# Two-bank softmax exponentials per step, with score, fill and V banks of PSUM reassigned and score/exp semaphores recounted per step

A Trainium2 kernel in raw Bass, reviewed for correctness before it was run.

## The reference

~~~python
import numpy as np
import jax
import jax.numpy as jnp
def _softmax(x, axis=-1):
    return jax.nn.softmax(x, axis=axis)
def _gelu(x):
    return jax.nn.gelu(x, approximate=True)
def _silu(x):
    return jax.nn.silu(x)
def _sigmoid(x):
    return jax.nn.sigmoid(x)
def _layernorm(x, axis=-1, eps=1e-5):
    m = jnp.mean(x, axis=axis, keepdims=True)
    v = jnp.var(x, axis=axis, keepdims=True)
    return (x - m) / jnp.sqrt(v + eps)
def _scatter_add(tgt, idx, src, axis=0):
    return tgt.at[idx].add(src)
def _segment_sum(src, seg, n):
    return jax.ops.segment_sum(src, seg, n)
kernel_name = 'mk_conv_seq_d1_conv_nhwc512_a6ee92'
def setup_inputs(seed: int = 0):
    np.random.seed(seed)
    _w = jnp.asarray
    def _rec_inputs():
        import jax
        import jax.numpy as jnp
        _gk = jax.random.key(seed)
        x = 7.22e-05 + 1 * jax.random.normal(jax.random.fold_in(_gk, 1), (16, 32, 32, 512), jnp.float32)
        return x
    x = _rec_inputs()
    def _L0_conv_setup():
        import jax, jax.numpy as jnp
        import numpy as np
        N_HEADS = 8
        D_HEAD = 64
        SCALE = D_HEAD ** (-0.5)
        key = jax.random.key(seed)
        k1, k2, k3 = jax.random.split(key, 3)
        B, H, W, C = (16, 32, 32, 512)
        ft = jax.random.normal(k1, (B, H, W, C), dtype=jnp.float32)
        w_qkv = jax.random.normal(k2, (C, N_HEADS * D_HEAD * 3), dtype=jnp.float32) * C ** (-0.5)
        b_qkv = jnp.zeros((N_HEADS * D_HEAD * 3,), dtype=jnp.float32)
        w_out = jax.random.normal(k3, (N_HEADS * D_HEAD, C), dtype=jnp.float32) * (N_HEADS * D_HEAD) ** (-0.5)
        b_out = jnp.zeros((C,), dtype=jnp.float32)
        return {'ft': ft, 'w_qkv': w_qkv, 'b_qkv': b_qkv, 'w_out': w_out, 'b_out': b_out}
    _L0_conv_all = _L0_conv_setup()
    _L0_conv_in = {k: v for k, v in _L0_conv_all.items() if k in ('w_qkv', 'b_qkv', 'w_out', 'b_out', )}
    del _L0_conv_all
    return {
        "x": x,
        "L0_conv_w_qkv": _L0_conv_in["w_qkv"],
        "L0_conv_b_qkv": _L0_conv_in["b_qkv"],
        "L0_conv_w_out": _L0_conv_in["w_out"],
        "L0_conv_b_out": _L0_conv_in["b_out"],
    }
def reference(x, L0_conv_w_qkv, L0_conv_b_qkv, L0_conv_w_out, L0_conv_b_out):
    import jax
    import jax.numpy as jnp
    def _L0_conv_ref(ft, w_qkv, b_qkv, w_out, b_out):
        import jax, jax.numpy as jnp
        import numpy as np
        N_HEADS = 8
        D_HEAD = 64
        SCALE = D_HEAD ** (-0.5)
        B, H, W, C = ft.shape
        N = H * W
        x = ft.reshape(B, N, C)
        qkv = x @ w_qkv + b_qkv
        qkv = qkv.reshape(B, N, N_HEADS, 3 * D_HEAD)
        q, k, v = jnp.split(qkv, 3, axis=-1)
        attn = jnp.einsum('bxhd,byhd->bxyh', q, k) * SCALE
        attn = jax.nn.softmax(attn, axis=2)
        res = jnp.einsum('bxyh,byhd->bxhd', attn, v)
        res = res.reshape(B, N, N_HEADS * D_HEAD)
        res = res @ w_out + b_out
        res = res + x
        return res.reshape(B, H, W, C)
    def _gn(v, G=32, eps=1e-5):
        B_, H_, W_, C_ = v.shape
        g = v.reshape(B_, H_, W_, G, C_ // G)
        m = jnp.mean(g, axis=(1, 2, 4), keepdims=True)
        s = jnp.var(g, axis=(1, 2, 4), keepdims=True)
        return ((g - m) / jnp.sqrt(s + eps)).reshape(v.shape)
    def _ln_c(v, eps=1e-6):
        m = jnp.mean(v, axis=-1, keepdims=True)
        s = jnp.var(v, axis=-1, keepdims=True)
        return (v - m) / jnp.sqrt(s + eps)
    def _ln_t(v, eps=1e-5):
        m = jnp.mean(v, axis=-1, keepdims=True)
        s = jnp.var(v, axis=-1, keepdims=True)
        return (v - m) / jnp.sqrt(s + eps)
    def _to_tokens(v):
        B_, H_, W_, C_ = v.shape
        return v.reshape(B_, H_ * W_, C_)
    def _from_tokens(t, like):
        return t.reshape(like.shape)
    x = _L0_conv_ref(x, L0_conv_w_qkv, L0_conv_b_qkv, L0_conv_w_out, L0_conv_b_out)
    return x
_drawn_inputs = setup_inputs
def setup_inputs(seed=0):
    import zlib
    import numpy as np
    out = dict(_drawn_inputs(seed))
    spreads = {'L0_conv_b_qkv': (0.0, 0.1), 'L0_conv_b_out': (0.0, 0.1)}
    factors = {}
    for name, (base, spread) in spreads.items():
        noise = np.random.default_rng([zlib.crc32(name.encode()), seed]).standard_normal(out[name].shape)
        drawn = base * np.exp(spread * noise) if base else spread * noise
        out[name] = jnp.asarray(drawn.astype(out[name].dtype))
    for name, factor in factors.items():
        out[name] = (out[name] * factor).astype(out[name].dtype)
    return out
~~~

## The kernel before

This version passed the check below.

~~~python
import math
from contextlib import ExitStack
import concourse.bass as bass
from concourse import mybir
P = 128
BATCH, HEIGHT, WIDTH, CH = 16, 32, 32, 512
TOKENS = HEIGHT * WIDTH
HEADS, DIM = 8, 64
SCALE = DIM ** -0.5
PROB_BIAS = 8 * math.log(2)
QKV = 3 * DIM
TOKEN_TILES = TOKENS // P
CH_TILES = CH // P
HALF = 512
HALVES = TOKENS // HALF
Q_TILES = HALF // P
UNITS = HEADS * HALVES
STEPS_PER_UNIT = 4
STEPS = UNITS * STEPS_PER_UNIT
KEYS_PER_STEP = TOKENS // STEPS_PER_UNIT // P
X_SLOTS, Y_SLOTS, P_SLOTS = 4, 4, 3
SCORE_BANKS = (0, 1, 2, 7)
PV_BANK = 6
V_WIDTH = 2 * DIM + 2
PV_W = DIM + 1
FIRST_SLOT = -5
LAST_SLOT = STEPS + 1
MAX_TILES = (((0, 1), (2,)), ((3, 4), ()), ((5, 6), (7,)), ((), ()))
MAX_TILES_OF_UNIT = {0: (((0, 1), ()), ((2, 3), ()), ((4, 5), ()), ((6, 7), ())),
                     1: (((0, 1), ()), ((2, 3), ()), ((4, 5), (6,)), ((7,), ()))}
def max_tiles_of_slot(s, late=False):
    unit, slot = divmod(s + 5, STEPS_PER_UNIT)
    if not 0 <= unit < UNITS:
        return []
    tiles = MAX_TILES_OF_UNIT.get(unit, MAX_TILES)
    return [("row_max", unit, n // 2, n % 2) for n in tiles[slot][late]]
def shift_unit_of_slot(s):
    unit, rest = divmod(s + 2, Q_TILES)
    return unit if rest == 0 and 0 <= unit < UNITS else None
TERMS = 3 * CH_TILES
QK_PARTS = ({-5: (0, 1), -4: (1, 4), -3: (4, 8), -2: (8, TERMS)}, {0: (0, 6), 1: (6, TERMS)})
V_OF_SLOT = {-5: (4,), -4: (5,), -3: (6,), -2: (7,)}
def fills_of_slot(s):
    parts = [(("v", t), 0, TERMS) for t in V_OF_SLOT.get(s, ())]
    for h in range(1, HEADS):
        begin = 8 * (h - 1)
        for half in range(2):
            if s - begin in QK_PARTS[half]:
                parts.append((("qk", h, half), *QK_PARTS[half][s - begin]))
    tail = {STEPS - 2: (("o_transpose", 0), ("o_transpose", 1)),
            STEPS - 1: (("project", 0), ("o_transpose", 2)),
            STEPS: (("project", 1), ("o_transpose", 3), ("project", 2))}
    return parts + [(w, 0, TERMS) for w in tail.get(s, ())]
def completed_in_slot(s):
    return [w for w, _, last in fills_of_slot(s) if last == TERMS]
def is_first_half(w):
    return w[0] == "qk" and w[2] == 0
def consumed_in_slot(s):
    return ([w for w in completed_in_slot(s - 1) if is_first_half(w)]
            + [w for w in completed_in_slot(s) if not is_first_half(w)])
def high_parts_in_slot(s):
    parts = [(w, "k") for w in completed_in_slot(s - 1) if is_first_half(w)]
    for w in completed_in_slot(s):
        parts.append((w, "q" if is_first_half(w) else "qk"))
    return parts
def named(*names):
    kinds = {"T": ("x_transpose",), "V": ("v",), "Q": ("qk", 0)}
    return [(*kinds[name[0]], int(name[1])) for name in names]
BEFORE = named("T0", "T1", "T2", "T3", "V0", "T4", "T5", "Q0", "T6", "T7", "V1", "V2", "Q1", "V3")
AFTER = [("o_transpose", 4), ("project", 3), ("o_transpose", 5), ("project", 4), ("o_transpose", 6),
         ("project", 5), ("o_transpose", 7), ("project", 6), ("project", 7)]
SLOTS = range(FIRST_SLOT, LAST_SLOT + 1)
MAX_ORDER = []
for _s in SLOTS:
    MAX_ORDER += max_tiles_of_slot(_s) + max_tiles_of_slot(_s, late=True)
    if shift_unit_of_slot(_s) is not None:
        MAX_ORDER.append(("shift", shift_unit_of_slot(_s)))
MAX_AT = {w: n for n, w in enumerate(MAX_ORDER)}
MAXES = len(MAX_ORDER)
FILL_ORDER = BEFORE + [w for _s in SLOTS for w, _, last in fills_of_slot(_s) if last == TERMS] + AFTER
FILL_AT = {w: n for n, w in enumerate(FILL_ORDER)}
FILLS = len(FILL_ORDER)
assert FILL_ORDER == BEFORE + [w for _s in SLOTS for w in consumed_in_slot(_s)] + AFTER
HI_ORDER = [w for w in FILL_ORDER if w[0] != "project"]
HI_AT = {w: n for n, w in enumerate(HI_ORDER)}
HIS = len(HI_ORDER)
def fill_banks():
    banks, after = {}, 0
    for n, w in enumerate(FILL_ORDER):
        if w[0] in ("o_transpose", "project"):
            banks[w] = (3, 4, 5)[after % 3]
            after += 1
        elif w[0] == "qk" and w[1] > 0:
            banks[w] = 3
        elif w in BEFORE:
            banks[w] = (6, 7, 0, 1, 2, 3)[n % 6]
        else:
            banks[w] = 6 + w[1] % 2
    return banks
FILL_BANK = fill_banks()
def last_in_bank(w):
    before = [u for u in FILL_ORDER[:FILL_AT[w]] if FILL_BANK[u] == FILL_BANK[w]]
    return before[-1] if before else None
POOL_STEPS = (0, 2, 3, 4, 6, 7)
LAST_UNIT_POOL_STEPS = (STEPS - 4, STEPS - 2)
def on_pool(s):
    if s >= STEPS - STEPS_PER_UNIT:
        return s in LAST_UNIT_POOL_STEPS
    return s % (HALVES * STEPS_PER_UNIT) in POOL_STEPS
def low_parts(s):
    return sum(on_pool(t) == on_pool(s) for t in range(s + 1))
LOW_PARTS = {who: sum(on_pool(t) == who for t in range(STEPS)) for who in (False, True)}
def signals(batch, per_batch, n):
    return batch * per_batch + n
def signals_led(batch, per_batch, n):
    return batch * per_batch + n + 1
def attention_block(nc: bass.Bass, x, w_qkv, b_qkv, w_out, b_out, out):
    f32, f32r, f16 = mybir.dt.float32, mybir.dt.float32r, mybir.dt.float16
    ALU, ACT, AX = mybir.AluOpType, mybir.ActivationFunctionType, mybir.AxisListType
    assert MAXES % 2 == 0
    x_tok = x.rearrange("b h w c -> b (h w) c")
    out_tok = out.rearrange("b h w c -> b (h w) c")
    with ExitStack() as ctx:
        def sb(name, shape, dt):
            return ctx.enter_context(nc.sbuf_tensor(name, shape, dt))
        def sem(name):
            return ctx.enter_context(nc.semaphore(name))
        wqkv_hi = sb("wqkv_hi", [P, CH_TILES, HEADS * QKV], f32r)
        wqkv_lo = sb("wqkv_lo", [P, CH_TILES, HEADS * QKV], f32r)
        wout_hi = sb("wout_hi", [P, CH_TILES, CH], f32r)
        wout_lo = sb("wout_lo", [P, CH_TILES, CH], f32r)
        xT_hi = sb("xT_hi", [P, CH_TILES, TOKENS], f32r)
        xT_lo = sb("xT_lo", [P, CH_TILES, TOKENS], f32r)
        x_in = sb("x_in", [P, X_SLOTS, CH], f32)
        o_heads = sb("o_heads", [P, TOKEN_TILES, CH], f32)
        v_parts = sb("v_parts", [P, TOKEN_TILES, HEADS, V_WIDTH], f16)
        k_lo_hi = sb("k_lo_hi", [P, 2, TOKENS], f32r)
        k_shift = sb("k_shift", [P, 2, TOKENS], f32r)
        q_hi_hi = sb("q_hi_hi", [P, 2, TOKENS], f32r)
        q_shift = sb("q_shift", [P, 2, TOKENS], f32r)
        p_full = sb("p_full", [P, 2, KEYS_PER_STEP, HALF], f32)
        p_hi = sb("p_hi", [P, P_SLOTS, KEYS_PER_STEP, HALF], f16)
        p_lo = sb("p_lo", [P, P_SLOTS, KEYS_PER_STEP, HALF], f16)
        y_tile = sb("y_tile", [P, Y_SLOTS, CH], f32)
        identity = sb("identity", [P, P], f32)
        qk_bias = sb("qk_bias", [P, HEADS], f32)
        v_bias = sb("v_bias", [P, CH_TILES], f32)
        out_bias = sb("out_bias", [P, CH], f32)
        minus_block = sb("minus_block", [Q_TILES, Q_TILES, P], f32)
        max_parts = sb("max_parts", [P, 2, Q_TILES, 2], f32)
        row_max = sb("row_max", [P, 2, Q_TILES], f32)
        prob_bias = sb("prob_bias", [P, 1], f32)
        inv_sum = sb("inv_sum", [P, Q_TILES], f32)
        stage = o_heads
        zeros = p_full[:, 0, 0, 0:P]
        bias_hi, bias_lo = k_lo_hi[:, 0, 0:CH], k_lo_hi[:, 1, 0:CH]
        psum = ctx.enter_context(nc.psum_tensor("psum", [P, 8, HALF], f32))
        pv = psum[:, PV_BANK, 0:Q_TILES * PV_W].rearrange("p (t e) -> p t e", e=PV_W)
        def max_bank(w):
            return psum[:, 4 + MAX_AT[w] % 2, :]
        def fill_bank(w):
            return psum[:, FILL_BANK[w], :]
        def score_bank(tile):
            return psum[:, SCORE_BANKS[tile % len(SCORE_BANKS)], :]
        weights_in = sem("weights_in")
        consts_in = sem("consts_in")
        w_hi_done = sem("w_hi_done")
        w_lo_done = sem("w_lo_done")
        bias_product = sem("bias_product")
        bias_ready = sem("bias_ready")
        consts_ready = sem("consts_ready")
        fixed_ready = sem("fixed_ready")
        x_loaded = [sem(f"x_loaded{k}") for k in range(X_SLOTS)]
        y_loaded = [sem(f"y_loaded{k}") for k in range(Y_SLOTS)]
        y_stored = [sem(f"y_stored{k}") for k in range(Y_SLOTS)]
        y_biased = sem("y_biased")
        fill_ready = sem("fill_ready")
        fill_done = sem("fill_done")
        hi_done = sem("hi_done")
        max_tile_ready = sem("max_tile_ready")
        max_tile_done = sem("max_tile_done")
        k_shift_ready = [sem(f"k_shift_ready{k}") for k in range(HALVES)]
        q_hi_hi_ready = [sem(f"q_hi_hi_ready{k}") for k in range(HALVES)]
        scores_ready = sem("scores_ready")
        exp_done = sem("exp_done")
        p_lo_ready = [sem(f"p_lo_ready{k}") for k in range(2)]
        DVE, POOL = False, True
        pv_done = sem("pv_done")
        max_ready = sem("max_ready")
        inv_ready = sem("inv_ready")
        o_ready = sem("o_ready")
        zeroed = sem("zeroed")
        block = ctx.enter_context(nc.Block())
        def score_tiles(step):
            return [KEYS_PER_STEP * step + n for n in range(KEYS_PER_STEP)]
        def key_tile(step, n):
            return KEYS_PER_STEP * (step % STEPS_PER_UNIT) + n
        @block.sync
        def _(sp):
            for k in range(Y_SLOTS):
                sp.sem_inc(y_stored[k])
            w_view = w_qkv.rearrange("(c p) n -> p c n", p=P)
            wo_view = w_out.rearrange("(c p) n -> p c n", p=P)
            for c in range(CH_TILES):
                for n in range(2):
                    sp.dma_start(stage[:, 2 * c + n, :], w_view[:, c, n * HALF:(n + 1) * HALF]).then_inc(weights_in, 16)
            with nc.allow_non_contiguous_dma(reason="biases, once"):
                sp.dma_start(qk_bias[:, :], b_qkv.rearrange("(h e) -> e h", e=QKV)[0:P, :]).then_inc(consts_in, 16)
                for parity in range(2):
                    sp.dma_start(v_bias[parity * DIM:(parity + 1) * DIM, :],
                                 b_qkv.rearrange("(c h e) -> h e c", h=2, e=QKV)[parity, 2 * DIM:QKV, :]).then_inc(consts_in, 16)
            sp.dma_start(out_bias[:, :], b_out.rearrange("(o n) -> o n", o=1).broadcast_to([P, CH])).then_inc(consts_in, 16)
            for t in range(X_SLOTS):
                sp.dma_start(x_in[:, t, :], x_tok[0, t * P:(t + 1) * P, :]).then_inc(x_loaded[t], 16)
            sp.wait_ge(w_lo_done, 8)
            for c in range(CH_TILES):
                sp.dma_start(stage[:, c, :], w_view[:, c, 2 * HALF:3 * HALF]).then_inc(weights_in, 16)
                sp.dma_start(stage[:, 4 + c, :], wo_view[:, c, :]).then_inc(weights_in, 16)
            def batch(i, last):
                def copy_hi(h):
                    for half in range(HALVES):
                        cols = slice(half * HALF, (half + 1) * HALF)
                        sp.wait_ge(hi_done, signals(i, HIS, HI_AT["qk", h, half] + 1))
                        sp.dma_start(k_shift[DIM:P, h % 2, cols].bitcast(f32),
                                     k_lo_hi[DIM:P, h % 2, cols].bitcast(f32)).then_inc(k_shift_ready[half], 16)
                        sp.dma_start(q_hi_hi[DIM:P, h % 2, cols].bitcast(f32),
                                     q_hi_hi[0:DIM, h % 2, cols].bitcast(f32)).then_inc(q_hi_hi_ready[half], 16)
                def y_load(t):
                    sp.dma_start(y_tile[:, t % Y_SLOTS, :], x_tok[i, t * P:(t + 1) * P, :]).then_inc(y_loaded[t % Y_SLOTS], 16)
                for t in range(X_SLOTS, TOKEN_TILES):
                    sp.wait_ge(fill_ready, signals(i, FILLS, FILL_AT["x_transpose", t - X_SLOTS] + 1))
                    sp.dma_start(x_in[:, t % X_SLOTS, :], x_tok[i, t * P:(t + 1) * P, :]).then_inc(x_loaded[t % X_SLOTS], 16)
                for k in range(Y_SLOTS):
                    sp.wait_ge(y_stored[k], signals_led(i, 32, 0))
                copy_hi(0)
                for t in range(Y_SLOTS):
                    y_load(t)
                if not last:
                    for t in range(X_SLOTS):
                        sp.wait_ge(fill_ready, signals(i, FILLS, FILL_AT["x_transpose", t + X_SLOTS] + 1))
                        sp.dma_start(x_in[:, t, :], x_tok[i + 1, t * P:(t + 1) * P, :]).then_inc(x_loaded[t], 16)
                for h in range(1, HEADS):
                    copy_hi(h)
                for t in range(TOKEN_TILES):
                    sp.wait_ge(fill_done, signals_led(i, FILLS, FILL_AT["project", t] + 1))
                    sp.dma_start(out_tok[i, t * P:(t + 1) * P, :], y_tile[:, t % Y_SLOTS, :]).then_inc(y_stored[t % Y_SLOTS], 16)
                    if t + Y_SLOTS < TOKEN_TILES:
                        sp.wait_ge(y_stored[t % Y_SLOTS], signals_led(i, 32, 16))
                        y_load(t + Y_SLOTS)
            with sp.Fori(0, BATCH - 1) as i:
                batch(i, False)
            batch(BATCH - 1, True)
            for k in range(Y_SLOTS):
                sp.wait_ge(y_stored[k], signals_led(BATCH, 32, 0))
        @block.gpsimd
        def _(pool):
            nc.gpsimd.memset(identity[:, :], 0.0).then_inc(consts_ready, 1)
            nc.gpsimd.memset(minus_block[:, :, :], 0.0).then_inc(consts_ready, 1)
            pool.wait_ge(consts_ready, 2)
            nc.gpsimd.affine_select(out=identity[:, :], in_=identity[:, :], compare_op=ALU.not_equal, fill=1.0,
                                    base=0, pattern=[[-1, P]], channel_multiplier=1).then_inc(consts_ready, 1)
            nc.gpsimd.affine_select(out=minus_block[:, :, :], in_=minus_block[:, :, :], compare_op=ALU.not_equal,
                                    fill=-1.0, base=0, pattern=[[-1, Q_TILES], [0, P]],
                                    channel_multiplier=1).then_inc(consts_ready, 1)
            pool.wait_ge(bias_ready, 1)
            pool.sem_inc(p_lo_ready[POOL])
            with pool.Fori(0, BATCH) as i:
                def step_lo(s):
                    pool.wait_ge(exp_done, signals_led(i, KEYS_PER_STEP * STEPS, score_tiles(s)[-1] + 1))
                    pool.wait_ge(pv_done, signals_led(i, STEPS, max(s + 1 - P_SLOTS, 0)))
                    nc.gpsimd.tensor_tensor(p_lo[:, s % P_SLOTS, :, :], p_full[:, s % 2, :, :],
                                            p_hi[:, s % P_SLOTS, :, :], ALU.subtract).then_inc(p_lo_ready[POOL], 1)
                def y_bias(t):
                    pool.wait_ge(y_loaded[t % Y_SLOTS], signals(i, 32, 16 * (t // Y_SLOTS + 1)))
                    nc.gpsimd.tensor_tensor(y_tile[:, t % Y_SLOTS, :], y_tile[:, t % Y_SLOTS, :], out_bias[:, :],
                                            ALU.add).then_inc(y_biased, 1)
                for s in range(0, LAST_SLOT + 1):
                    if s < STEPS and on_pool(s):
                        step_lo(s)
                    if s % STEPS_PER_UNIT == 2 and s // STEPS_PER_UNIT < Y_SLOTS:
                        y_bias(s // STEPS_PER_UNIT)
                for t in range(Y_SLOTS, TOKEN_TILES):
                    y_bias(t)
        @block.tensor
        def _(pe):
            pe.wait_ge(consts_ready, 4)
            pe.wait_ge(w_lo_done, 2 * TOKEN_TILES + CH_TILES)
            pe.wait_ge(fixed_ready, 1)
            for c in range(CH_TILES):
                cols = slice(c * P, (c + 1) * P)
                nc.tensor.matmul(psum[:, 5, :], bias_hi[:, cols], wout_hi[:, c, :], start=c == 0, stop=False)
                nc.tensor.matmul(psum[:, 5, :], bias_hi[:, cols], wout_lo[:, c, :], start=False, stop=False)
                last = nc.tensor.matmul(psum[:, 5, :], bias_lo[:, cols], wout_hi[:, c, :], start=False,
                                        stop=c == CH_TILES - 1)
            last.then_inc(bias_product, 1)
            pe.sem_inc(pv_done)
            with pe.Fori(0, BATCH) as i:
                def claim_fill(w):
                    before = last_in_bank(w)
                    if before is None and FILL_BANK[w] in SCORE_BANKS:
                        pe.wait_ge(exp_done, signals_led(i, KEYS_PER_STEP * STEPS, 0))
                    if before is not None:
                        pe.wait_ge(fill_done, signals_led(i, FILLS, FILL_AT[before] + 1))
                    elif FILL_BANK[w] == 3:
                        pe.wait_ge(fill_done, signals_led(i, FILLS, 0))
                    if before is None and FILL_BANK[w] == PV_BANK:
                        pe.wait_ge(o_ready, signals_led(i, UNITS, 0))
                    if before is None and FILL_BANK[w] in (4, 5):
                        pe.wait_ge(max_tile_done, signals_led(i, MAXES, MAXES))
                    return fill_bank(w)
                def claim_max(w):
                    n = MAX_AT[w]
                    if n < 2:
                        pe.wait_ge(fill_done, signals_led(i, FILLS, 0))
                    else:
                        pe.wait_ge(max_tile_done, signals_led(i, MAXES, n - 1))
                    return max_bank(w)
                def three_terms(a_hi, a_lo, b_hi, b_lo):
                    return [pair for c in range(CH_TILES) for pair in
                            ((a_hi(c), b_hi(c)), (a_hi(c), b_lo(c)), (a_lo(c), b_hi(c)))]
                def v_cols(w):
                    return lambda c: w[:, c, :].rearrange("p (h e) -> p h e", e=QKV)[:, :, 2 * DIM:QKV]
                def terms_of(w):
                    if w[0] == "qk":
                        toks = slice(w[2] * HALF, (w[2] + 1) * HALF)
                        cols = slice(w[1] * QKV, w[1] * QKV + 2 * DIM)
                        return three_terms(lambda c: wqkv_hi[:, c, cols], lambda c: wqkv_lo[:, c, cols],
                                           lambda c: xT_hi[:, c, toks], lambda c: xT_lo[:, c, toks])
                    toks = slice(w[1] * P, (w[1] + 1) * P)
                    left = lambda c: xT_hi[:, c, toks], lambda c: xT_lo[:, c, toks]
                    if w[0] == "v":
                        return three_terms(*left, v_cols(wqkv_hi), v_cols(wqkv_lo))
                    return three_terms(*left, lambda c: wout_hi[:, c, :], lambda c: wout_lo[:, c, :])
                def projection(w, first, last):
                    if first == 0:
                        claim_fill(w)
                        source = {"qk": lambda: ("x_transpose", 4 * w[2] + 3), "v": lambda: ("x_transpose", w[1]),
                                  "project": lambda: ("o_transpose", w[1])}[w[0]]()
                        pe.wait_ge(fill_done, signals_led(i, FILLS, FILL_AT[source] + 1))
                    for n, (a, b) in list(enumerate(terms_of(w)))[first:last]:
                        matmul = nc.tensor.matmul(fill_bank(w), a, b, start=n == 0, stop=n == TERMS - 1)
                    if last == TERMS:
                        matmul.then_inc(fill_ready, 1)
                def transpose(w):
                    dst, t = claim_fill(w), w[1]
                    if w[0] == "x_transpose":
                        pe.wait_ge(x_loaded[t % X_SLOTS], signals(i, 32, 16 * (t // X_SLOTS + 1)))
                        src = x_in[:, t % X_SLOTS, :]
                    else:
                        pe.wait_ge(o_ready, signals_led(i, UNITS, UNITS - 1 + t // Q_TILES))
                        src = o_heads[:, t, :]
                    for c in range(CH_TILES):
                        last = nc.tensor.transpose(dst[:, c * P:(c + 1) * P], src[:, c * P:(c + 1) * P], identity[:, :])
                    last.then_inc(fill_ready, 1)
                def fill(w, first=0, last=TERMS):
                    if w[0] in ("x_transpose", "o_transpose"):
                        transpose(w)
                    else:
                        projection(w, first, last)
                def row_max_tile(w):
                    _, u, q_tile, k_half = w
                    h, half = divmod(u, HALVES)
                    dst = claim_max(w)
                    pe.wait_ge(fill_done, signals_led(i, FILLS, FILL_AT["qk", h, 1] + 1))
                    pe.wait_ge(q_hi_hi_ready[half], signals(i, HEADS * 16, (h + 1) * 16))
                    q0 = half * HALF + q_tile * P
                    nc.tensor.matmul(dst, q_hi_hi[:, h % 2, q0:q0 + P],
                                     k_lo_hi[:, h % 2, k_half * HALF:(k_half + 1) * HALF],
                                     start=True, stop=True).then_inc(max_tile_ready, 1)
                def shift_tile(u):
                    dst = claim_max(("shift", u))
                    pe.wait_ge(max_ready, signals_led(i, UNITS, u + 1))
                    nc.tensor.transpose(dst[0:Q_TILES, 0:P], row_max[:, u % 2, :],
                                        identity[:, :]).then_inc(max_tile_ready, 1)
                def step_scores(s):
                    u = s // STEPS_PER_UNIT
                    h, half = divmod(u, HALVES)
                    if s == 0:
                        pe.wait_ge(fill_done, signals_led(i, FILLS, FILL_AT[BEFORE[-1]] + 1))
                    if s % STEPS_PER_UNIT == 0:
                        pe.wait_ge(max_tile_done, signals_led(i, MAXES, MAX_AT["shift", u] + 1))
                        if half == 0:
                            for k in range(HALVES):
                                pe.wait_ge(k_shift_ready[k], signals(i, HEADS * 16, (h + 1) * 16))
                    cols = slice(half * HALF, (half + 1) * HALF)
                    for n, tile in enumerate(score_tiles(s)):
                        pe.wait_ge(exp_done, signals_led(i, KEYS_PER_STEP * STEPS, max(tile + 1 - len(SCORE_BANKS), 0)))
                        keys = slice(key_tile(s, n) * P, (key_tile(s, n) + 1) * P)
                        nc.tensor.matmul(score_bank(tile), k_lo_hi[:, h % 2, keys], q_hi_hi[:, h % 2, cols],
                                         start=True, stop=False)
                        nc.tensor.matmul(score_bank(tile), k_shift[:, h % 2, keys], q_shift[:, h % 2, cols],
                                         start=False, stop=True).then_inc(scores_ready, 1)
                def step_pv(s):
                    u = s // STEPS_PER_UNIT
                    h = u // HALVES
                    if s == 0:
                        pe.wait_ge(fill_done, signals_led(i, FILLS, FILL_AT["v", TOKEN_TILES - 1] + 1))
                    if s % STEPS_PER_UNIT == 0:
                        pe.wait_ge(o_ready, signals_led(i, UNITS, u))
                    pe.wait_ge(exp_done, signals_led(i, KEYS_PER_STEP * STEPS, score_tiles(s)[-1] + 1))
                    pe.wait_ge(p_lo_ready[on_pool(s)], signals_led(i, LOW_PARTS[on_pool(s)], low_parts(s)))
                    for n in range(KEYS_PER_STEP):
                        kt = key_tile(s, n)
                        for qt in range(Q_TILES):
                            qs = slice(qt * P, (qt + 1) * P)
                            hi, lo = p_hi[:, s % P_SLOTS, n, qs], p_lo[:, s % P_SLOTS, n, qs]
                            nc.tensor.matmul(pv[:, qt, :], hi, v_parts[:, kt, h, DIM:DIM + PV_W],
                                             start=kt == 0 and qt == 0, stop=False, skip_group_check=True)
                            nc.tensor.matmul(pv[:, qt, 0:DIM], hi, v_parts[:, kt, h, 0:DIM],
                                             start=False, stop=False, skip_group_check=True)
                            last = nc.tensor.matmul(pv[:, qt, :], lo, v_parts[:, kt, h, DIM:DIM + PV_W],
                                                    start=False, stop=kt == TOKEN_TILES - 1, skip_group_check=True)
                    last.then_inc(pv_done, 1)
                for w in BEFORE:
                    fill(w)
                for s in SLOTS:
                    if s == STEPS:
                        step_pv(s - 1)
                    for w in max_tiles_of_slot(s):
                        row_max_tile(w)
                    fills_after_scores = s >= 0 and s % (HALVES * STEPS_PER_UNIT) == 0
                    if not fills_after_scores:
                        for part in fills_of_slot(s):
                            fill(*part)
                    if 0 <= s + 1 < STEPS:
                        step_scores(s + 1)
                    if fills_after_scores:
                        for part in fills_of_slot(s):
                            fill(*part)
                    for w in max_tiles_of_slot(s, late=True):
                        row_max_tile(w)
                    if shift_unit_of_slot(s) is not None:
                        shift_tile(shift_unit_of_slot(s))
                    if 1 <= s < STEPS:
                        step_pv(s - 1)
                for w in AFTER:
                    fill(w)
        @block.scalar
        def _(act):
            for n in range(2 * TOKEN_TILES):
                rnd, slot = divmod(n, 8)
                if slot == 0:
                    act.wait_ge(weights_in, 128 * (rnd + 1))
                if rnd == 0:
                    c, part = divmod(slot, 2)
                    dst = wqkv_hi[:, c, part * HALF:(part + 1) * HALF]
                elif slot < CH_TILES:
                    dst = wqkv_hi[:, slot, 2 * HALF:3 * HALF]
                else:
                    dst = wout_hi[:, slot - CH_TILES, :]
                nc.scalar.copy(dst, stage[:, slot, :]).then_inc(w_hi_done, 1)
            act.wait_ge(consts_in, 64)
            act.wait_ge(fixed_ready, 1)
            for c in range(CH_TILES):
                nc.scalar.activation(bias_hi[:, c * P:(c + 1) * P], zeros, ACT.Identity, bias=v_bias[:, c:c + 1]).then_inc(w_hi_done, 1)
            act.sem_inc(exp_done)
            with act.Fori(0, BATCH) as i:
                def transposed_hi(w):
                    t = w[1]
                    act.wait_ge(fill_ready, signals(i, FILLS, FILL_AT[w] + 1))
                    nc.scalar.copy(xT_hi[:, :, t * P:(t + 1) * P],
                                   fill_bank(w).rearrange("p (c k) -> p c k", c=CH_TILES)).then_inc(hi_done, 1)
                def qk_hi(w, matrices):
                    _, h, half = w
                    cols = slice(half * HALF, (half + 1) * HALF)
                    act.wait_ge(fill_ready, signals(i, FILLS, FILL_AT[w] + 1))
                    if "q" in matrices:
                        nc.scalar.activation(q_hi_hi[0:DIM, h % 2, cols], fill_bank(w)[0:DIM, :], ACT.Identity,
                                             bias=qk_bias[0:DIM, h:h + 1])
                    if "k" in matrices:
                        nc.scalar.activation(k_lo_hi[DIM:P, h % 2, cols], fill_bank(w)[DIM:P, :], ACT.Identity,
                                             bias=qk_bias[DIM:P, h:h + 1]).then_inc(hi_done, 1)
                def v_hi(w):
                    act.wait_ge(fill_ready, signals(i, FILLS, FILL_AT[w] + 1))
                    nc.scalar.copy(v_parts[:, w[1], :, DIM:2 * DIM],
                                   fill_bank(w).rearrange("p (h d) -> p h d", d=DIM)).then_inc(hi_done, 1)
                def take_hi(w, matrices="qk"):
                    if w[0] == "v":
                        v_hi(w)
                    elif w[0] == "qk":
                        qk_hi(w, matrices)
                    elif w[0] in ("x_transpose", "o_transpose"):
                        transposed_hi(w)
                def exp_tile(s, n):
                    tile = score_tiles(s)[n]
                    act.wait_ge(scores_ready, signals(i, KEYS_PER_STEP * STEPS, tile + 1))
                    if n == 0:
                        if s < 2:
                            for who in (False, True):
                                act.wait_ge(p_lo_ready[who], signals_led(i, LOW_PARTS[who], 0))
                        else:
                            act.wait_ge(p_lo_ready[on_pool(s - 2)],
                                        signals_led(i, LOW_PARTS[on_pool(s - 2)], low_parts(s - 2)))
                        act.wait_ge(pv_done, signals_led(i, STEPS, max(s + 1 - P_SLOTS, 0)))
                    nc.scalar.activation(p_full[:, s % 2, n, :], score_bank(tile), ACT.Exp, scale=SCALE, bias=prob_bias[:, :])
                    nc.scalar.activation(p_hi[:, s % P_SLOTS, n, :], score_bank(tile), ACT.Exp,
                                         scale=SCALE, bias=prob_bias[:, :]).then_inc(exp_done, 1)
                for w in BEFORE:
                    take_hi(w)
                for s in SLOTS:
                    if 0 <= s < STEPS:
                        exp_tile(s, 0)
                    if 0 <= s < STEPS:
                        exp_tile(s, 1)
                    for part in high_parts_in_slot(s):
                        take_hi(*part)
                for w in AFTER:
                    take_hi(w)
        @block.vector
        def _(dve):
            nc.vector.memset(k_shift[0:DIM, :, :].bitcast(f32), 0.0).then_inc(zeroed, 1)
            nc.vector.memset(q_shift[0:DIM, :, :].bitcast(f32), 0.0)
            nc.vector.memset(v_parts[:, :, :, 2 * DIM:V_WIDTH], 1.0)
            nc.vector.memset(zeros, 0.0)
            nc.vector.memset(prob_bias[:, :], PROB_BIAS)
            dve.wait_ge(zeroed, 1)
            nc.vector.memset(k_shift[0:Q_TILES, :, :].bitcast(f32), 1.0).then_inc(fixed_ready, 1)
            for n in range(2 * TOKEN_TILES):
                rnd, slot = divmod(n, 8)
                dve.wait_ge(w_hi_done, n + 1)
                if rnd == 0:
                    c, part = divmod(slot, 2)
                    where = (slice(None), c, slice(part * HALF, (part + 1) * HALF))
                    hi, lo = wqkv_hi[where], wqkv_lo[where]
                elif slot < CH_TILES:
                    where = (slice(None), slot, slice(2 * HALF, 3 * HALF))
                    hi, lo = wqkv_hi[where], wqkv_lo[where]
                else:
                    hi, lo = wout_hi[:, slot - CH_TILES, :], wout_lo[:, slot - CH_TILES, :]
                nc.vector.tensor_tensor(lo, stage[:, slot, :], hi.bitcast(f32), ALU.subtract).then_inc(w_lo_done, 1)
            dve.wait_ge(consts_in, 64)
            for c in range(CH_TILES):
                dve.wait_ge(w_hi_done, 2 * TOKEN_TILES + c + 1)
                cols = slice(c * P, (c + 1) * P)
                nc.vector.tensor_scalar(bias_lo[:, cols], bias_hi[:, cols].bitcast(f32), v_bias[:, c:c + 1], -1.0,
                                        ALU.subtract, ALU.mult).then_inc(w_lo_done, 1)
            dve.wait_ge(bias_product, 1)
            nc.vector.tensor_tensor(out_bias[:, :], psum[:, 5, :], out_bias[:, :], ALU.add).then_inc(bias_ready, 1)
            dve.wait_ge(consts_ready, 4)
            for led in (fill_done, max_tile_done, p_lo_ready[DVE], o_ready, max_ready):
                dve.sem_inc(led)
            with dve.Fori(0, BATCH) as i:
                def transposed_lo(w):
                    t = w[1]
                    dve.wait_ge(hi_done, signals(i, HIS, HI_AT[w] + 1))
                    toks = slice(t * P, (t + 1) * P)
                    nc.vector.tensor_tensor(xT_lo[:, :, toks], fill_bank(w).rearrange("p (c k) -> p c k", c=CH_TILES),
                                            xT_hi[:, :, toks].bitcast(f32), ALU.subtract).then_inc(fill_done, 1)
                def v_lo(w):
                    t = w[1]
                    dve.wait_ge(hi_done, signals(i, HIS, HI_AT[w] + 1))
                    nc.vector.tensor_tensor(v_parts[:, t, :, 0:DIM], fill_bank(w).rearrange("p (h d) -> p h d", d=DIM),
                                            v_parts[:, t, :, DIM:2 * DIM], ALU.subtract).then_inc(fill_done, 1)
                def qk_lo(w):
                    _, h, half = w
                    src = fill_bank(w)
                    dve.wait_ge(hi_done, signals(i, HIS, HI_AT[w] + 1))
                    cols = slice(half * HALF, (half + 1) * HALF)
                    nc.vector.scalar_tensor_tensor(k_lo_hi[0:DIM, h % 2, cols], src[DIM:P, :], qk_bias[DIM:P, h:h + 1],
                                                   k_lo_hi[DIM:P, h % 2, cols].bitcast(f32), ALU.add, ALU.subtract)
                    nc.vector.scalar_tensor_tensor(q_shift[DIM:P, h % 2, cols], src[0:DIM, :], qk_bias[0:DIM, h:h + 1],
                                                   q_hi_hi[0:DIM, h % 2, cols].bitcast(f32), ALU.add,
                                                   ALU.subtract).then_inc(fill_done, 1)
                def project_add(w):
                    t = w[1]
                    dve.wait_ge(y_biased, signals(i, TOKEN_TILES, t + 1))
                    y = y_tile[:, t % Y_SLOTS, :]
                    nc.vector.tensor_tensor(y, fill_bank(w), y, ALU.add).then_inc(fill_done, 1)
                def take(w):
                    dve.wait_ge(fill_ready, signals(i, FILLS, FILL_AT[w] + 1))
                    {"x_transpose": transposed_lo, "o_transpose": transposed_lo, "v": v_lo, "qk": qk_lo,
                     "project": project_add}[w[0]](w)
                def row_max_part(w):
                    _, u, q_tile, k_half = w
                    dve.wait_ge(max_tile_ready, signals(i, MAXES, MAX_AT[w] + 1))
                    if (q_tile, k_half) == (0, 0):
                        dve.wait_ge(max_ready, signals_led(i, UNITS, max(u - 1, 0)))
                    nc.vector.reduce_max(max_parts[:, u % 2, q_tile, k_half:k_half + 1], max_bank(w),
                                         AX.X).then_inc(max_tile_done, 1)
                def join_max(u):
                    dve.wait_ge(max_tile_done, signals_led(i, MAXES, MAX_AT["row_max", u, Q_TILES - 1, 1] + 1))
                    nc.vector.tensor_reduce(row_max[:, u % 2, :], max_parts[:, u % 2, :, :], AX.X,
                                            ALU.max).then_inc(max_ready, 1)
                def shift_rows(u):
                    h, half = divmod(u, HALVES)
                    w = ("shift", u)
                    dve.wait_ge(max_tile_ready, signals(i, MAXES, MAX_AT[w] + 1))
                    nc.vector.tensor_tensor(
                        q_shift[0:Q_TILES, h % 2, half * HALF:(half + 1) * HALF].rearrange("r (t q) -> r t q", q=P),
                        max_bank(w)[0:Q_TILES, 0:P].rearrange("r (o q) -> r o q", o=1).broadcast_to([Q_TILES, Q_TILES, P]),
                        minus_block[:, :, :], ALU.mult).then_inc(max_tile_done, 1)
                def step_lo(s):
                    dve.wait_ge(exp_done, signals_led(i, KEYS_PER_STEP * STEPS, score_tiles(s)[-1] + 1))
                    dve.wait_ge(pv_done, signals_led(i, STEPS, max(s + 1 - P_SLOTS, 0)))
                    nc.vector.tensor_tensor(p_lo[:, s % P_SLOTS, :, :], p_full[:, s % 2, :, :],
                                            p_hi[:, s % P_SLOTS, :, :], ALU.subtract).then_inc(p_lo_ready[DVE], 1)
                def unit_output(u):
                    h, half = divmod(u, HALVES)
                    dve.wait_ge(pv_done, signals_led(i, STEPS, STEPS_PER_UNIT * (u + 1)))
                    nc.vector.reciprocal(inv_sum[:, :].rearrange("p (t o) -> p t o", o=1),
                                         pv[:, :, DIM:PV_W]).then_inc(inv_ready, 1)
                    dve.wait_ge(inv_ready, signals(i, UNITS, u + 1))
                    nc.vector.tensor_tensor(
                        o_heads[:, half * Q_TILES:(half + 1) * Q_TILES, h * DIM:(h + 1) * DIM], pv[:, :, 0:DIM],
                        inv_sum[:, :].rearrange("p (t o) -> p t o", o=1).broadcast_to([P, Q_TILES, DIM]),
                        ALU.mult).then_inc(o_ready, 1)
                for w in BEFORE:
                    take(w)
                for s in SLOTS:
                    if s >= STEPS:
                        if s == STEPS:
                            unit_output(UNITS - 1)
                        for w in consumed_in_slot(s):
                            take(w)
                    for w in max_tiles_of_slot(s):
                        row_max_part(w)
                        if w[2:] == (Q_TILES - 1, 1):
                            join_max(w[1])
                    if s < 0:
                        for w in consumed_in_slot(s):
                            take(w)
                    if 5 <= s < STEPS and s % STEPS_PER_UNIT == 1:
                        unit_output((s - 5) // STEPS_PER_UNIT)
                    if 0 <= s < STEPS and not on_pool(s):
                        step_lo(s)
                    for w in max_tiles_of_slot(s, late=True):
                        row_max_part(w)
                        if w[2:] == (Q_TILES - 1, 1):
                            join_max(w[1])
                    if 0 <= s < STEPS:
                        for w in consumed_in_slot(s):
                            take(w)
                    if shift_unit_of_slot(s) is not None:
                        shift_rows(shift_unit_of_slot(s))
                for w in AFTER:
                    take(w)
_INPUTS = ["x", "L0_conv_w_qkv", "L0_conv_b_qkv", "L0_conv_w_out", "L0_conv_b_out"]
def kernel(**inputs):
    import numpy as np
    import concourse.bacc as bacc
    from concourse.bass_utils import run_bass_kernel_spmd
    nc = bacc.Bacc("TRN2", target_bir_lowering=False, num_devices=1)
    arrays, args = {}, []
    for name in _INPUTS:
        a = np.ascontiguousarray(inputs[name])
        arrays[f"in_{name}"] = a
        args.append(nc.dram_tensor(f"in_{name}", a.shape, mybir.dt.from_np(a.dtype), kind="ExternalInput").ap())
    result = nc.dram_tensor("result", (BATCH, HEIGHT, WIDTH, CH), mybir.dt.float32, kind="ExternalOutput").ap()
    attention_block(nc, *args, result)
    done = run_bass_kernel_spmd(nc, [arrays], core_ids=[0])
    return done.results[0]["result"]
~~~

## The change

The change makes ScalarE exponentiate a whole 256-key step with one instruction per output, instead of one per 128-key tile, so the fixed cost of each ACTIVATE is paid half as often. To make the two score tiles of a step contiguous in PSUM, scores move to banks 0 to 3 as two alternating pairs, and the steady projection fills move from bank 3 to bank 7. `scores_ready` and `exp_done` then count steps rather than tiles, and every wait on them is restated in steps.

~~~diff
--- before.py
+++ after.py
@@ -18,9 +18,10 @@
 STEPS_PER_UNIT = 4
 STEPS = UNITS * STEPS_PER_UNIT
 KEYS_PER_STEP = TOKENS // STEPS_PER_UNIT // P
 X_SLOTS, Y_SLOTS, P_SLOTS = 4, 4, 3
-SCORE_BANKS = (0, 1, 2, 7)
+SCORE_BANKS = (0, 1, 2, 3)
+FILL_BANK_STEADY = 7
 PV_BANK = 6
 V_WIDTH = 2 * DIM + 2
 PV_W = DIM + 1
 FIRST_SLOT = -5
@@ -87,16 +88,16 @@
 def fill_banks():
     banks, after = {}, 0
     for n, w in enumerate(FILL_ORDER):
         if w[0] in ("o_transpose", "project"):
-            banks[w] = (3, 4, 5)[after % 3]
+            banks[w] = (FILL_BANK_STEADY, 4, 5)[after % 3]
             after += 1
         elif w[0] == "qk" and w[1] > 0:
-            banks[w] = 3
+            banks[w] = FILL_BANK_STEADY
         elif w in BEFORE:
             banks[w] = (6, 7, 0, 1, 2, 3)[n % 6]
         else:
-            banks[w] = 6 + w[1] % 2
+            banks[w] = (6, 3)[w[1] % 2]
     return banks
 FILL_BANK = fill_banks()
 def last_in_bank(w):
     before = [u for u in FILL_ORDER[:FILL_AT[w]] if FILL_BANK[u] == FILL_BANK[w]]
@@ -159,10 +160,10 @@
         def max_bank(w):
             return psum[:, 4 + MAX_AT[w] % 2, :]
         def fill_bank(w):
             return psum[:, FILL_BANK[w], :]
-        def score_bank(tile):
-            return psum[:, SCORE_BANKS[tile % len(SCORE_BANKS)], :]
+        def score_banks(s):
+            return psum[:, KEYS_PER_STEP * (s % 2):KEYS_PER_STEP * (s % 2 + 1), :]
         weights_in = sem("weights_in")
         consts_in = sem("consts_in")
         w_hi_done = sem("w_hi_done")
         w_lo_done = sem("w_lo_done")
@@ -190,10 +191,8 @@
         inv_ready = sem("inv_ready")
         o_ready = sem("o_ready")
         zeroed = sem("zeroed")
         block = ctx.enter_context(nc.Block())
-        def score_tiles(step):
-            return [KEYS_PER_STEP * step + n for n in range(KEYS_PER_STEP)]
         def key_tile(step, n):
             return KEYS_PER_STEP * (step % STEPS_PER_UNIT) + n
         @block.sync
         def _(sp):
@@ -265,9 +264,9 @@
             pool.wait_ge(bias_ready, 1)
             pool.sem_inc(p_lo_ready[POOL])
             with pool.Fori(0, BATCH) as i:
                 def step_lo(s):
-                    pool.wait_ge(exp_done, signals_led(i, KEYS_PER_STEP * STEPS, score_tiles(s)[-1] + 1))
+                    pool.wait_ge(exp_done, signals_led(i, STEPS, s + 1))
                     pool.wait_ge(pv_done, signals_led(i, STEPS, max(s + 1 - P_SLOTS, 0)))
                     nc.gpsimd.tensor_tensor(p_lo[:, s % P_SLOTS, :, :], p_full[:, s % 2, :, :],
                                             p_hi[:, s % P_SLOTS, :, :], ALU.subtract).then_inc(p_lo_ready[POOL], 1)
                 def y_bias(t):
@@ -297,12 +296,12 @@
             with pe.Fori(0, BATCH) as i:
                 def claim_fill(w):
                     before = last_in_bank(w)
                     if before is None and FILL_BANK[w] in SCORE_BANKS:
-                        pe.wait_ge(exp_done, signals_led(i, KEYS_PER_STEP * STEPS, 0))
+                        pe.wait_ge(exp_done, signals_led(i, STEPS, 0))
                     if before is not None:
                         pe.wait_ge(fill_done, signals_led(i, FILLS, FILL_AT[before] + 1))
-                    elif FILL_BANK[w] == 3:
+                    elif FILL_BANK[w] == FILL_BANK_STEADY:
                         pe.wait_ge(fill_done, signals_led(i, FILLS, 0))
                     if before is None and FILL_BANK[w] == PV_BANK:
                         pe.wait_ge(o_ready, signals_led(i, UNITS, 0))
                     if before is None and FILL_BANK[w] in (4, 5):
@@ -376,29 +375,32 @@
                     u = s // STEPS_PER_UNIT
                     h, half = divmod(u, HALVES)
                     if s == 0:
                         pe.wait_ge(fill_done, signals_led(i, FILLS, FILL_AT[BEFORE[-1]] + 1))
+                    if s == 1:
+                        pe.wait_ge(fill_done, signals_led(i, FILLS, FILL_AT["v", TOKEN_TILES - 1] + 1))
                     if s % STEPS_PER_UNIT == 0:
                         pe.wait_ge(max_tile_done, signals_led(i, MAXES, MAX_AT["shift", u] + 1))
                         if half == 0:
                             for k in range(HALVES):
                                 pe.wait_ge(k_shift_ready[k], signals(i, HEADS * 16, (h + 1) * 16))
                     cols = slice(half * HALF, (half + 1) * HALF)
-                    for n, tile in enumerate(score_tiles(s)):
-                        pe.wait_ge(exp_done, signals_led(i, KEYS_PER_STEP * STEPS, max(tile + 1 - len(SCORE_BANKS), 0)))
+                    pe.wait_ge(exp_done, signals_led(i, STEPS, max(s - 1, 0)))
+                    for n in range(KEYS_PER_STEP):
                         keys = slice(key_tile(s, n) * P, (key_tile(s, n) + 1) * P)
-                        nc.tensor.matmul(score_bank(tile), k_lo_hi[:, h % 2, keys], q_hi_hi[:, h % 2, cols],
+                        nc.tensor.matmul(score_banks(s)[:, n, :], k_lo_hi[:, h % 2, keys], q_hi_hi[:, h % 2, cols],
                                          start=True, stop=False)
-                        nc.tensor.matmul(score_bank(tile), k_shift[:, h % 2, keys], q_shift[:, h % 2, cols],
-                                         start=False, stop=True).then_inc(scores_ready, 1)
+                        last = nc.tensor.matmul(score_banks(s)[:, n, :], k_shift[:, h % 2, keys],
+                                                q_shift[:, h % 2, cols], start=False, stop=True)
+                    last.then_inc(scores_ready, 1)
                 def step_pv(s):
                     u = s // STEPS_PER_UNIT
                     h = u // HALVES
                     if s == 0:
                         pe.wait_ge(fill_done, signals_led(i, FILLS, FILL_AT["v", TOKEN_TILES - 1] + 1))
                     if s % STEPS_PER_UNIT == 0:
                         pe.wait_ge(o_ready, signals_led(i, UNITS, u))
-                    pe.wait_ge(exp_done, signals_led(i, KEYS_PER_STEP * STEPS, score_tiles(s)[-1] + 1))
+                    pe.wait_ge(exp_done, signals_led(i, STEPS, s + 1))
                     pe.wait_ge(p_lo_ready[on_pool(s)], signals_led(i, LOW_PARTS[on_pool(s)], low_parts(s)))
                     for n in range(KEYS_PER_STEP):
                         kt = key_tile(s, n)
                         for qt in range(Q_TILES):
@@ -480,29 +482,25 @@
                     elif w[0] == "qk":
                         qk_hi(w, matrices)
                     elif w[0] in ("x_transpose", "o_transpose"):
                         transposed_hi(w)
-                def exp_tile(s, n):
-                    tile = score_tiles(s)[n]
-                    act.wait_ge(scores_ready, signals(i, KEYS_PER_STEP * STEPS, tile + 1))
-                    if n == 0:
-                        if s < 2:
-                            for who in (False, True):
-                                act.wait_ge(p_lo_ready[who], signals_led(i, LOW_PARTS[who], 0))
-                        else:
-                            act.wait_ge(p_lo_ready[on_pool(s - 2)],
-                                        signals_led(i, LOW_PARTS[on_pool(s - 2)], low_parts(s - 2)))
-                        act.wait_ge(pv_done, signals_led(i, STEPS, max(s + 1 - P_SLOTS, 0)))
-                    nc.scalar.activation(p_full[:, s % 2, n, :], score_bank(tile), ACT.Exp, scale=SCALE, bias=prob_bias[:, :])
-                    nc.scalar.activation(p_hi[:, s % P_SLOTS, n, :], score_bank(tile), ACT.Exp,
+                def exp_step(s):
+                    act.wait_ge(scores_ready, signals(i, STEPS, s + 1))
+                    if s < 2:
+                        for who in (False, True):
+                            act.wait_ge(p_lo_ready[who], signals_led(i, LOW_PARTS[who], 0))
+                    else:
+                        act.wait_ge(p_lo_ready[on_pool(s - 2)],
+                                    signals_led(i, LOW_PARTS[on_pool(s - 2)], low_parts(s - 2)))
+                    act.wait_ge(pv_done, signals_led(i, STEPS, max(s + 1 - P_SLOTS, 0)))
+                    nc.scalar.activation(p_full[:, s % 2, :, :], score_banks(s), ACT.Exp, scale=SCALE, bias=prob_bias[:, :])
+                    nc.scalar.activation(p_hi[:, s % P_SLOTS, :, :], score_banks(s), ACT.Exp,
                                          scale=SCALE, bias=prob_bias[:, :]).then_inc(exp_done, 1)
                 for w in BEFORE:
                     take_hi(w)
                 for s in SLOTS:
                     if 0 <= s < STEPS:
-                        exp_tile(s, 0)
-                    if 0 <= s < STEPS:
-                        exp_tile(s, 1)
+                        exp_step(s)
                     for part in high_parts_in_slot(s):
                         take_hi(*part)
                 for w in AFTER:
                     take_hi(w)
@@ -589,9 +587,9 @@
                         q_shift[0:Q_TILES, h % 2, half * HALF:(half + 1) * HALF].rearrange("r (t q) -> r t q", q=P),
                         max_bank(w)[0:Q_TILES, 0:P].rearrange("r (o q) -> r o q", o=1).broadcast_to([Q_TILES, Q_TILES, P]),
                         minus_block[:, :, :], ALU.mult).then_inc(max_tile_done, 1)
                 def step_lo(s):
-                    dve.wait_ge(exp_done, signals_led(i, KEYS_PER_STEP * STEPS, score_tiles(s)[-1] + 1))
+                    dve.wait_ge(exp_done, signals_led(i, STEPS, s + 1))
                     dve.wait_ge(pv_done, signals_led(i, STEPS, max(s + 1 - P_SLOTS, 0)))
                     nc.vector.tensor_tensor(p_lo[:, s % P_SLOTS, :, :], p_full[:, s % 2, :, :],
                                             p_hi[:, s % P_SLOTS, :, :], ALU.subtract).then_inc(p_lo_ready[DVE], 1)
                 def unit_output(u):
~~~

## The check

The check is the build for the chip, then a run in the instruction-level simulator with its race detector on. The run must end, and the outputs must be finite and agree with the reference within bounds. The ways it can end:

A. it passes
B. a data race: two accesses to the same memory (SBUF, PSUM or DRAM) that nothing orders, a PSUM bank conflict among them
C. a semaphore race: a wait that different increments can meet, or an increment or clear that is not ordered with a wait and can change what the wait sees
D. deadlock or hang: instructions wait on each other for ever, whether the build finds the cycle, the simulator stops, or the run times out
E. NaN or inf turns up in an output or on the way
F. wrong values: finite, but they differ from the reference by more than the check allows
G. a read of memory that was never written or still holds another tile's data, or an access out of bounds
H. the build refuses the kernel: no space, an operand or instruction that the hardware rules do not allow, or a check of the builder such as low-precision accumulation
I. the chip stops the program with an error

## The review, before the run

**Score pairs (most rewritten).** Step s uses banks `2*(s%2)` and the next one. PE writes them and ACT reads them.
- PE reuse is ordered by `pe.wait_ge(exp_done, signals_led(i, STEPS, max(s - 1, 0)))`. For s = 5 in batch 0 the threshold is 5: one lead plus steps 0 to 3. Step 3 is the last user of that pair.
- For s = 0 and 1 the threshold is 64i + 1, so all earlier batches are finished. STEPS = 64 is even, so pair parity holds across batches.
- The single `last.then_inc(scores_ready, 1)` sits on the last of four matmuls, and matmuls complete in program order. ACT waits for `signals(i, STEPS, s + 1)`.

**Counts.** `exp_done` gets one lead and 64 increments per batch, on the second activation, so p_full is covered by ACT order as before. The waits in Pool `step_lo`, DVE `step_lo`, `step_pv`, `claim_fill` and `step_scores` all use STEPS. No use of `score_tiles` or `score_bank` remains.

**Bank map of BEFORE.** n = 0..13 gives T0:6, T1:7, T2:0, T3:1, V0:2, T4:3, T5:6, Q0:7, T6:0, T7:1, V1:2, V2:3, Q1:6, V3:7. Later V4:6, V5:3, V6:6, V7:3, and qk of heads 1 and up use 7.

**Bank 3 changes role within a batch (least trusted place).**
- V7 is filled in slot -2. Scores of step 1 write banks 2 and 3 from slot 0. The old wait at s = 0 covers only V3.
- The added `if s == 1:` wait on `FILL_AT["v", TOKEN_TILES - 1] + 1` covers V7, and V5 with it.
- It cannot hang: DVE takes V7 in slot -2, and ACT rounds it in slot -2, ahead of `exp_step(0)`.
- Step 0 touches only banks 0 and 1, whose last fills T6 and T7 precede V3.
- In the next batch T4 is the first fill of bank 3. It has no predecessor and is in SCORE_BANKS, so it waits for all exponentials.

**Bank 7.**
- qk(1,0) accumulates from slot -5 to -2. No V fill uses bank 7 in that span, so its open group is not cleared and `last_in_bank` returns V3, already issued. Had odd V tiles stayed in 7, the claim would have named V7, issued later; the move to 3 avoids that.
- qk(1,1) waits for qk(1,0), consumed by DVE in slot -1.
- The tail rotates over (7, 4, 5). T1 of the next batch takes the `elif FILL_BANK[w] == FILL_BANK_STEADY` branch and waits for all previous fills. That needs only work of the previous batch, `project_add`, loads and stores among it, so there is no cycle.

**Banks 4, 5 and 6.** Max tiles still wait on `fill_done`, tail fills on `max_tile_done`, T0 on `o_ready`. PV step 0 still waits for V7, and so for V6.

**Deadlock.** Previously the second tile of step s+1 already needed the second exponential of step s-1, with only matmuls in between. The stronger wait on the first tile adds no new dependence. ACT already ran both tiles before the high parts.

**p_full, p_hi, p_lo.** p_full[s%2] waits for the low part of s-2. p_hi[s%3] waits for PV through s-3. Both conditions are unchanged.

**k/q double buffers.** ACT overwrites head 0's k half with head 2 in slot 7, after `exp_step(7)`, whose `scores_ready` covers every read by head 0. The q half is overwritten in slot 6, after unit 0's reads. The DVE and DMA writers follow through `hi_done`.

**Shapes and hardware rules.** Input and outputs are all [128, 2, 512]. The input is 1024 contiguous fp32 values across two banks. The Trainium skill's Advanced Engine Details allows one instruction to read several PSUM banks, and its ScalarE page gives a 4K free-dimension limit for PSUM. Each matmul output is still one bank. ACT's pair is disjoint from the pair PE writes and from DVE's banks.

**Numerics.** The arithmetic per element is unchanged, and the accumulation order is the same.

Chances: A 93%, B 2%, C 0.5%, D 1.5%, E 0.3%, F 0.7%, G 0.5%, H 1.2%, I 0.3%.

Forecast: A

## The result

The version passed the check. It also gave the right result on a Trainium2 chip.

## An earlier try

An earlier version of this change deadlocked:

~~~text
DeadlockException: Deadlock detected!
simulate(): machine quiescent with 7 timeline(s) still parked — deadlock:
  core 0 I-197: parked on SemWait { wait: SyncWait { sync_type: semaphore, id: 123, ant_name: Some("hi_done"), wait_mode: sem_ge_reg, wait_value: None, wait_reg: Some("SP_tmp_194") }, receive_overhead_ns: 0 }
  core 0 I-424: parked on SemWait { wait: SyncWait { sync_type: semaphore, id: 131, ant_name: Some("exp_done"), wait_mode: sem_ge_reg, wait_value: None, wait_reg: Some("Pool_tmp_420") }, receive_overhead_ns: 8 }
  core 0 I-4675: parked on SemWait { wait: SyncWait { sync_type: semaphore, id: 121, ant_name: Some("fill_ready"), wait_mode: sem_ge_reg, wait_value: None, wait_reg: Some("Activation_tmp_4672") }, receive_overhead_ns: 8 }
  core 0 I-4677: parked on DeviceAcquire { device: Engine { engine: Activation, component: WAIT_STAGE }, role: OTHER, parts: DeviceParts { mask: 65535, mode: 0 } }
  core 0 I-5571: parked on SemWait { wait: SyncWait { sync_type: semaphore, id: 124, ant_name: Some("max_tile_ready"), wait_mode: sem_ge_reg, wait_value: None, wait_reg: Some("DVE_tmp_5568") }, receive_overhead_ns: 7 }
[cut]
~~~

From that version to this one:

~~~diff
--- before.py
+++ after.py
@@ -96,7 +96,7 @@
         elif w in BEFORE:
             banks[w] = (6, 7, 0, 1, 2, 3)[n % 6]
         else:
-            banks[w] = 6 + w[1] % 2
+            banks[w] = (6, 3)[w[1] % 2]
     return banks
 FILL_BANK = fill_banks()
 def last_in_bank(w):
@@ -300,7 +300,7 @@
                         pe.wait_ge(exp_done, signals_led(i, STEPS, 0))
                     if before is not None:
                         pe.wait_ge(fill_done, signals_led(i, FILLS, FILL_AT[before] + 1))
-                    elif FILL_BANK[w] == 3:
+                    elif FILL_BANK[w] == FILL_BANK_STEADY:
                         pe.wait_ge(fill_done, signals_led(i, FILLS, 0))
                     if before is None and FILL_BANK[w] == PV_BANK:
                         pe.wait_ge(o_ready, signals_led(i, UNITS, 0))
@@ -376,6 +376,8 @@
                     h, half = divmod(u, HALVES)
                     if s == 0:
                         pe.wait_ge(fill_done, signals_led(i, FILLS, FILL_AT[BEFORE[-1]] + 1))
+                    if s == 1:
+                        pe.wait_ge(fill_done, signals_led(i, FILLS, FILL_AT["v", TOKEN_TILES - 1] + 1))
                     if s % STEPS_PER_UNIT == 0:
                         pe.wait_ge(max_tile_done, signals_led(i, MAXES, MAX_AT["shift", u] + 1))
                         if half == 0:
~~~

## Which parts matter

Each of these was run through the same check:

- the change without its part at lines 301 to 380 (from `pe.wait_ge(exp_done, signals_led(i, KEYS_PER_STEP * STEPS, 0))`) of the kernel before: failed with a data race ("PsumBankConflict: PSUM bank conflict (core 0): PE WRITE(psum) and the earlier DVE READ(psum) both use PSUM bank 7, partitions 0-31, and nothing orders them: the earlier instruction is DVE instruction #300 and engine PE is only synchronized with DVE instructions through #298. Two engines may not access one 2048-byte PSUM bank within the same 32-partition quadrant at the same time, reads included and whether or not their bytes overlap (here partitions 0-127 on DVE and 0-127 on PE): the bank is one single-ported RAM per partition and the hardware does not a")

## Why

**Bank 7, first claim of qk(1,0).** `QK_PARTS` starts this fill in slot -5 and completes it in slot -2. `FILL_ORDER` goes by completion, and in slot -2 V7 is listed ahead of it. In the earlier try, odd V tiles used bank 7 (`6 + w[1] % 2`), so `last_in_bank` returned V7.

In PE's code the order is: V4 in slot -5, then the claim of qk(1,0) in slot -5, then V7 in slot -2. The claim waits for `fill_done` of V7, and V7's matmuls stand behind that claim on the same engine. PE waits for its own later work.

The deadlock report fits. DVE is parked on `max_tile_ready`, and after V4 its next wait is for the slot -4 max tiles. Activation is parked on `fill_ready`, and its next fill after V4 is V5. PE's own line is not among those printed.

`(6, 3)[w[1] % 2]` moves V5 and V7 to bank 3. The predecessor is then V3, already issued, and no V fill starts in bank 7 while the qk group is open.

**Bank 7, across batches.** The tail rotation has 16 fills, with index 15 (project 7) in bank 7. The next batch's T1 is the first fill there, so `last_in_bank` gives None. Only `elif FILL_BANK[w] == FILL_BANK_STEADY:` makes T1 wait for all fills of the earlier batches.

The run without lines 301 to 380 shows the failure: a PE write and a DVE read of bank 7, unordered. The DVE read covers partitions 0-127, which rules out `qk_lo`. All other bank 7 fills have a predecessor in their own batch, so T1 against project 7 is the pair that fits.

**Exp count in `claim_fill`.** The removed part also restored `KEYS_PER_STEP * STEPS`. In the second batch that asks for 129 when one lead and 64 steps give 65. T2 would wait for ever, but T1 comes first, and the race ended that run. This hang alone was not run.

**Bank 3, V7 to scores of step 1.** The line `if s == 1:` states the order, but an existing line already implies it. `step_scores(0)` waits for `MAX_AT["shift", u] + 1`. On DVE, `shift_rows(0)` stands at the end of slot -2, after `take` of V7 in that slot, and V7's `v_lo` waits for ACT's `hi_done`. By the code the new wait looks redundant. The run without the part names bank 7 and no bank 3 conflict, but it does not isolate this wait.

**Score pairs.** `signals_led(i, STEPS, max(s - 1, 0))` means step s starts after the exponentials of step s - 2, the last user of its pair. STEPS is 64, so parity carries over batches. A threshold one lower would let PE write a pair ACT may still read (not run).

**Bank 3 into the next batch.** T4 is the first fill there and takes the `SCORE_BANKS` branch. It waits for 64i + 1, which is every earlier exponential.

**Not settled.** The three edits in lines 301 to 380 were removed together, so only the bank 7 guard is shown to be needed. The necessity of the `s == 1` wait was not tested.

## On a chip

A run on a Trainium2 chip is reported and gave the right result, so values and completion are settled for that run. The Trainium skill's PSUM page says a collision arises when two engines touch a bank and quadrant at the same time, so the orderings rest on the semaphore lines and the race detector rather than on one run's timing. No timing is shown, so the intended saving from fewer ACTIVATE instructions remains open.

## The review in hindsight

The forecast was right. The deciding step was in the bank 7 paragraph: the review asked which fill `last_in_bank` names for a fill that opens in slot -5 but is listed at its completion. It concluded that with odd V tiles in bank 7 "the claim would have named V7, issued later". The earlier try deadlocked in a way that fits this. The review also tied T1 of the next batch to `elif FILL_BANK[w] == FILL_BANK_STEADY`, the guard whose loss the partial run reports as a bank 7 conflict.

Two points are weak, though neither is a false step. First, "The old wait at s = 0 covers only V3" is true of that one line, read as reaching no further than V3, but not of step 0. The same function waits on `max_tile_done` for the shift of unit 0, and DVE performs that shift after taking V7 in slot -2. The new wait at step 1 was therefore credited with an order the code already had.

Second, bank 3 was named the place of least trust. Both failures shown lead back to the claims of bank 7, in its predecessor lookup and its guard across batches.

## What to carry to other kernels

When PSUM banks trade roles, list each bank's users in issue order and check the first claim in every loop trip: a guard written for a literal bank number must move with the role. Where a claim waits for the predecessor in a completion-ordered list, check fills that begin early and end late, since the list may name a predecessor that the same engine issues later. When a semaphore starts to count larger units, restate every threshold with a number from the second trip, because in the first trip a wrong factor can be multiplied by zero.
